# A change to a kernel

A Trainium2 kernel in raw Bass. Each change is traced through the code before it is run; then its result is given, and at the end why.

## The inputs

From the reference program:

~~~python
kernel_name = 'mk_decoder_preln_d1_seqx_r8_6a9439'
~~~

The reference program's inputs, by name, type and shape:

~~~text
x: float32 [4, 256, 128]
ctx_1024: float32 [4, 64, 128]
L0_attn_w_qkv: float32 [128, 384]
L0_attn_ln_w: float32 [128]
L0_attn_w_proj: float32 [128, 128]
L0_xattn_ln_gamma: float32 [128]
L0_xattn_ln_beta: float32 [128]
L0_xattn_w_q: float32 [128, 1024]
L0_xattn_w_kv: float32 [128, 2048]
L0_xattn_w_out: float32 [1024, 128]
L0_xattn_b_out: float32 [128]
L0_xattn_gate: float32 [1]
L0_ffn_router_w: float32 [16, 128]
L0_ffn_bias: float32 [16]
L0_ffn_gate_w: float32 [16, 128, 128]
L0_ffn_up_w: float32 [16, 128, 128]
L0_ffn_down_w: float32 [16, 128, 128]
L0_ffn_sh_gate_w: float32 [128, 256]
L0_ffn_sh_up_w: float32 [128, 256]
L0_ffn_sh_down_w: float32 [256, 128]
~~~

## The kernel

This version passes the check below. Parts that the changes do not touch are left out, as marked.

~~~python
from contextlib import ExitStack
import concourse.bass as bass
from concourse import mybir
F32 = mybir.dt.float32
F32R = mybir.dt.float32r
ALU = mybir.AluOpType
ACT = mybir.ActivationFunctionType
AX = mybir.AxisListType
P = 128
QUAD = 32
def decoder_layer(
    nc: bass.Bass,
# ... lines 13 to 33 left out
):
    B, T, D = x_in.shape
    NT = B * T // P
    TPB = T // P
    LS = 32
    HD = 8
    H1 = D // HD
# ... lines 41 to 43 left out
    VA = HR * (HD + 1)
    CTX = ctx_in.shape[1]
    INNER = w_q.shape[1]
    DH = 64
    H2 = INNER // DH
    NPAIR = H2 // 2
    E, _, F = gate_w.shape
    NSH = sh_gate_w.shape[1] // F
    NE = E + NSH
    NGRP = 4
    EPG = E // NGRP
    TOPK = 4
    CHUNK = 512
    NCH = B * T // CHUNK
    TPC = CHUNK // P
    RING = 4
# ... lines 60 to 62 left out
    assert D == P and F == P and CTX == 64 and HR == 4 and NR * QUAD == P and LS == QUAD
    with ExitStack() as ctx:
# ... lines 65 to 68 left out
        wide = ctx.enter_context(nc.psum_tensor("banks", [P, 8, 512], F32))
        bank = [wide[:, i, :] for i in range(8)]
        wqkv_sb = sb("wqkv_sb", [P, 3 * D])
        wproj_sb = sb("wproj_sb", [P, D])
        wq_sb = sb("wq_sb", [P, INNER])
        wkv_sb = sb("wkv_sb", [P, 2 * INNER])
        wout_sb = sb("wout_sb", [P, NPAIR, D])
# ... lines 76 to 78 left out
        row = sb("row", [1, D])
        rowb = sb("rowb", [P, E + 1])
        rw_sb = sb("rw_sb", [E, D])
        rwT = sb("rwT", [P, E])
        ctx_sb = sb("ctx_sb", [P, 2, D])
        gu_w = sb("gu_w", [P, RING, 2, F])
        gu_hi = sb("gu_hi", [P, RING, 2, F], F32R)
        gu_lo = sb("gu_lo", [P, RING, 2, F], F32R)
        dn_w = sb("dn_w", [P, NE, D])
# ... lines 88 to 94 left out
        x = sb("x", [P, NT, D])
# ... lines 96 to 100 left out
        xn2 = sb("xn2", [P, NT, D])
        xn3 = sb("xn3", [P, 2, D])
        act = sb("act", [P, 4, CHUNK])
        xn1 = act[:, 0:2, :].rearrange("p a (b d) -> p (a b) d", d=D)
        xnT = act[:, 2:4, :].rearrange("p a (b q) -> p (a b) q", q=2 * P)
        sq = sb("sq", [P, 2, 2, 2, D])
# ... lines 107 to 109 left out
        q_raw = sb("q_raw", [P, B, 2, D])
        kn = sb("kn", [P, B, 2, D])
# ... lines 112 to 122 left out
        wqT = sb("wqT", [P, NPAIR, D])
        kv_sb = sb("kv_sb", [P, NPAIR, 2, B * CTX])
        qk_fold = sb("qk_fold", [P, B, H2, CTX])
        vo_fold = sb("vo_fold", [P, NPAIR, B, D])
# ... lines 127 to 133 left out
        x3T = sb("x3T", [P, 2, P])
        x3hi = sb("x3hi", [P, NT * P], F32R)
        x3lo = sb("x3lo", [P, NT * P], F32R)
        eneg = sb("eneg", [P, NT, E])
        score = sb("score", [P, NT, E])
        biased = sb("biased", [P, NT, E])
        r_a = sb("r_a", [P, NT, E])
        r_b = sb("r_b", [P, NT, E])
        r_c = sb("r_c", [P, NT, E])
# ... lines 143 to 151 left out
        combine = sb("combine", [P, NT, E])
        zero_col = sb("zero_col", [P, 2])
        keep = sb("keep", [P, NT, E])
# ... lines 155 to 168 left out
        gu_l = [sem(f"gu_loaded{i}") for i in range(RING)]
        dn_l = sem("dn_loaded")
# ... lines 171 to 225 left out
        p2T_s = sem("p2_transposed")
        p2Tc_s = sem("p2T_copied")
        o2_s = sem("out2")
        res2_s = sem("residual2")
        wsplit_hi = sem("w_hi")
        wsplit_lo = sem("w_lo")
        x3T_s = sem("x3T_copied")
        x3hi_s = sem("x3hi")
        x3lo_s = sem("x3lo")
        lg_s = sem("logits")
        eneg_s = sem("exp_logits")
        route = sem("route_step")
        comb_s = sem("combine_ready")
        h_s = sem("h_done")
        u_s = sem("u_done")
        sil_s = sem("silu_done")
        g_s = sem("act_done")
        y_s = sem("down_done")
        acc_s = sem("accumulated")
        XA = [bank[n] for n in (0, 1, 6, 7)]
        XB = [bank[n] for n in (2, 3, 4, 5)]
        PV, P1T = bank[4], bank[5]
        FOLD = 6
# ... lines 249 to 261 stand in the diff
            0: ([("kv", 2)], [("kv", 3)]),
            1: ([("A", 0)], [("kv", 4)]),
            2: ([("kv", 5)], [("A", 1)]),
            3: ([("kv", 6)], [("A", 2)]),
            4: ([("kv", 7)], [("A", 3)]),
            5: ([("VW", 0)], []),
            6: ([("VW", 1)], [("x2", 0)]),
            7: ([("VW", 2)], [("x2", 1)]),
            8: ([("VW", 3)], [("x2", 2)]),
            9: ([("rw", 0)], []),
            10: ([("x2", 3)], []),
        }
        units = units_before + [u for i in sorted(units_at) for us in units_at[i] for u in us]
        unit_no = {u: n for n, u in enumerate(units)}
        STEPS = 2 * NT + 3
        def fold_banks(u):
            if u[0] == "ctx":
                return {7}
            if u[0] == "wq":
                return {4, 5}
            if u[0] == "kv":
                return {2 + u[1] if u[1] < 2 else FOLD + u[1] % 2}
            if u[0] in ("x2", "rw"):
# ... lines 285 to 293 left out
        def _(sp):
            xt = x_in.rearrange("b (n p) d -> b p n d", p=P)
            def load_expert(e, slot):
                ed = bass.ds(e, 1)
                sp.dma_start(gu_w[:, slot, 0, :], gate_w[ed].rearrange("e d f -> (e d) f")).then_inc(gu_l[slot], 16)
                sp.dma_start(gu_w[:, slot, 1, :], up_w[ed].rearrange("e d f -> (e d) f")).then_inc(gu_l[slot], 16)
# ... lines 300 to 307 left out
            sp.dma_start(rowb[:, E:E + 1], gate.partition_broadcast(P)).then_inc(rowb_l, 16)
            sp.dma_start(rowb[:, 0:E], router_bias.partition_broadcast(P)).then_inc(rowb_l, 16)
# ... lines 310 to 315 left out
            for n in range(NSH):
                sp.dma_start(gu_w[:, n, 0, :], sh_gate_w[:, n * F:(n + 1) * F]).then_inc(gu_l[n], 16)
                sp.dma_start(gu_w[:, n, 1, :], sh_up_w[:, n * F:(n + 1) * F]).then_inc(gu_l[n], 16)
            for e in range(RING - NSH):
                load_expert(e, NSH + e)
            sp.dma_start(dn_w[:, 0:NSH, :], sh_down_w.rearrange("(e f) d -> f e d", f=F)).then_inc(dn_l, 16)
            sp.dma_start(dn_w[:, NSH:NE, :], down_w.rearrange("e f d -> f e d")).then_inc(dn_l, 16)
            with sp.Fori(0, TURNS - 1) as it:
                for m in range(RING):
                    sp.wait_ge(wsplit_lo, it * RING + (m + 1))
                    load_expert(it * RING + (RING - NSH + m), m)
            for n in range(TURNS * RING, NE):
                sp.wait_ge(wsplit_lo, n - RING + 1)
                load_expert(n - NSH, n % RING)
            ot = out.rearrange("b (n p) d -> (b n) p d", p=P)
            for t in range(NT):
                sp.wait_ge(acc_s, NT * E + t + 1)
# ... lines 333 to 339 left out
        def _(pool):
            def norm_scale(n, t, scale, eps):
                pool.wait_ge(mv_s[n], t + 1)
                pool.tensor_scalar(ve[:, n, t, :], mv[:, n, t, 1:2], scale, eps, ALU.mult, ALU.add).then_inc(ve_s[n], 1)
# ... lines 344 to 376 left out
            def rms(p):
                pool.wait_ge(ss_s, p + 1)
                pool.tensor_scalar(ms[:, p, :], ss[:, p, :], 1.0 / D, RMS_EPS, ALU.mult, ALU.add).then_inc(ms_s, 1)
# ... lines 380 to 400 left out
            def split_weights(n, slot, turn):
                pool.wait_ge(gu_l[slot], turn * 32 + 32)
                pool.tensor_tensor(gu_hi[:, slot, :, :], gu_w[:, slot, :, :],
                                   zero_col[:, :].unsqueeze(2).to_broadcast([P, 2, F]), ALU.add).then_inc(wsplit_hi, 1)
                pool.wait_ge(wsplit_hi, n + 1)
                pool.tensor_tensor(gu_lo[:, slot, :, :], gu_w[:, slot, :, :], gu_hi[:, slot, :, :].bitcast(F32),
                                   ALU.subtract).then_inc(wsplit_lo, 1)
            norm_scale_pair(0)
            norm_scale_pair(1)
            norm_scale_pair(2)
            rms(0)
            norm_scale_pair(3)
            rms(1)
            causal_mask()
            rms(2)
            value_ones()
            rms(3)
            late_constants()
            for i in range(STEPS):
                if 2 <= i < NT + 2:
                    norm_scale(1, i - 2, 1.0 + LN_EPS, LN_EPS * LN_EPS)
                    norm_apply(1, i - 2, xn2[:, i - 2, :])
                if 3 <= i < 3 + RING:
                    split_weights(i - 3, i - 3, 0)
                if i == NT:
                    norm_p2(pool, 0)
                if NT + 3 <= i < 2 * NT + 3:
                    norm_scale(2, i - NT - 3, 1.0, LN_EPS)
                    norm_apply(2, i - NT - 3, xn3[:, (i - NT - 3) % 2, :])
                if NT + 2 <= i < 2 * NT:
                    norm_p2(pool, i - NT - 1)
# ... lines 432 to 438 stand in the diff
                split_weights(n, n % RING, n // RING)
        @block.scalar
        def _(sc):
            def copy_xnT(p):
                sc.wait_ge(xT_s[0], p + 1)
                sc.copy(xnT[:, p, :], XA[p][:, 0:2 * P]).then_inc(xnT_s, 1)
            def square(p):
                sc.wait_ge(qk_s, p + 1)
                if p >= 2:
                    sc.wait_ge(ss_s, p - 1)
                sc.activation(sq[:, p % 2, :, :, :].rearrange("p a n d -> p (a n d)"), XB[p], ACT.Square).then_inc(sq_s, 1)
            def copy_q(p):
                sc.copy(q_raw[:, p, :, :], XB[p].rearrange("p (a n d) -> p a n d", a=2, n=2)[:, :, 0, :]).then_inc(q_s, 1)
            def copy_qT(p):
                sc.wait_ge(qTp_s, p + 1)
                sc.copy(qT[:, p, :], XA[p][:, 0:2 * P]).then_inc(qT_s, 1)
            def copy_v(p):
                sc.wait_ge(v_s, p + 1)
                if p == 0:
                    sc.wait_ge(vbd_zero, 2)
                for h in range(HR):
                    hs = slice(QUAD * h, QUAD * (h + 1))
                    last = sc.copy(vbd[hs, 2 * p:2 * p + 2, :, :, h, 0:HD].rearrange("p t g r d -> p (t g r) d"),
                                   XA[p][hs, 2 * P:4 * P].rearrange("p (c d) -> p c d", d=HD))
                last.then_inc(vbd_s, 1)
            def gate_tanh():
                sc.wait_ge(rowb_l, 32)
                sc.activation(tgate[:, :], rowb[:, E:E + 1], ACT.Tanh).then_inc(tg_r, 1)
            def exp1(t):
# ... lines 468 to 470 left out
                sc.activation(p1[:, t % 2, :], s1[:, t % 2, :, :].rearrange("p r k -> p (r k)"),
                              ACT.Exp).then_inc(p1_s, 1)
# ... lines 473 to 482 left out
            def copy_fold(u):
                kind, j = u
# ... lines 485 to 487 left out
                if kind == "ctx":
                    sc.copy(ctxT[:, :, :].rearrange("p b s -> p (b s)"), bank[7][:, 0:B * CTX]).then_inc(f_copied, 1)
                elif kind == "wq":
                    sc.activation(wqT[:, :, :].rearrange("p j d -> p (j d)"),
                                  wide[:, 4:6, :].rearrange("p n s -> p (n s)"), ACT.Copy,
                                  scale=float(DH) ** -0.5).then_inc(f_copied, 1)
                elif kind == "kv":
                    sc.copy(kv_sb[:, j, :, :].rearrange("p m s -> p (m s)"),
                            bank[min(fold_banks(u))]).then_inc(f_copied, 1)
                elif kind == "A":
                    sc.copy(qk_fold[:, :, 4 * j:4 * j + 4, :].rearrange("p b n s -> p n b s"),
                            both.rearrange("p (n b s) -> p n b s", n=4, b=B)).then_inc(f_copied, 1)
                elif kind == "x2":
                    if j == 0:
                        sc.wait_ge(small_l, 32)
                    sc.activation(xn2T[:, j, :], T1[:, XN2COL:XN2COL + 2 * P], ACT.Identity, scale=gamma_col[:, :],
                                  bias=beta_col[:, :]).then_inc(f_copied, 1)
                elif kind == "rw":
                    sc.copy(rwT[:, :], T1[:, RWCOL:RWCOL + E]).then_inc(f_copied, 1)
                else:
                    if j == 0:
                        sc.wait_ge(tg_r, 1)
                    sc.activation(vo_fold[:, 2 * j:2 * j + 2, :, :].rearrange("p j b d -> p (j b d)"), both, ACT.Copy,
                                  scale=tgate[:, :]).then_inc(f_copied, 1)
            def exp2(t):
                p = p2[:, t % 4, :, :].rearrange("p h k -> p (h k)")
                sc.wait_ge(sub2_s, t + 1)
                sc.activation(p, p, ACT.Exp).then_inc(p2_s, 1)
            def copy_p2T(t):
                for n in range(2):
                    sc.wait_ge(p2T_s, 2 * t + n + 1)
                    if t >= 1:
                        sc.wait_ge(o2_s, t)
                    sc.copy(p2T[:, 4 * n:4 * n + 4, :].rearrange("p j q -> p (j q)"), PT2[n]).then_inc(p2Tc_s, 1)
            def silu(k, j):
                sc.wait_ge(h_s, k + 1)
                if j >= 2:
                    sc.wait_ge(g_s, k - 1)
                sc.activation(sil[:, j % 2, :], bank[2 * (j % 2)], ACT.Silu).then_inc(sil_s, 1)
            def copy_x3T(t):
                sc.wait_ge(xT_s[2], t + 1)
                if t >= 2:
                    sc.wait_ge(x3lo_s, t - 1)
                    sc.wait_ge(lg_s, t - 1)
# ... lines 532 to 540 stand in the diff
            sc.copy(vbd[:, NT // 2:NT, :, :, :, :].rearrange("p t g r h d -> p (t g r h d)"),
                    zero_col[:, 0:1].to_broadcast([P, NT // 2 * NG * NR * VA])).then_inc(vbd_zero, 1)
            copy_xnT(0)
            copy_fold(("ctx", 0))
            square(0)
            copy_xnT(1)
            copy_q(0)
            copy_fold(("wq", 0))
            square(1)
            copy_qT(0)
            copy_xnT(2)
            copy_q(1)
            copy_v(0)
            square(2)
            copy_q(2)
            copy_qT(1)
            copy_fold(("kv", 0))
            copy_xnT(3)
            copy_v(1)
            square(3)
            copy_q(3)
            copy_qT(2)
            copy_fold(("kv", 1))
            copy_v(2)
            copy_qT(3)
            copy_v(3)
            for i in range(NT):
                if i >= 1:
                    copy_p1T(i - 1)
                for u in units_of(i, 0):
                    copy_fold(u)
                exp1(i)
                for u in units_of(i, 1):
                    copy_fold(u)
                if i >= 1:
                    copy_yT(i - 1)
                if i == 2:
                    gate_tanh()
            copy_p1T(NT - 1)
            exp2(0)
            for u in units_of(NT, 0) + units_of(NT, 1):
                copy_fold(u)
            copy_yT(NT - 1)
            for i in range(NT + 1, STEPS):
                for u in units_of(i, 0):
# ... lines 586 to 601 stand in the diff
                    silu(it * TURN + j, j)
        @block.vector
        def _(dve):
            def norm_stats(n, t):
                dve.wait_ge((res1_s, res2_s)[n - 1], t + 1)
                dve.bn_stats(stats[:, n, t % 2, :], x[:, t, :]).then_inc(bn_s[n], 1)
                dve.wait_ge(bn_s[n], t + 1)
                dve.bn_aggr(mv[:, n, t, :], stats[:, n, t % 2, :]).then_inc(mv_s[n], 1)
            def norm_stats_pair(p):
                dve.wait_ge(x_in_s[p], 32 if p == 0 else 16)
                for t in (2 * p, 2 * p + 1):
                    dve.bn_stats(stats1[:, t, :], x[:, t, :]).then_inc(bn_s[0], 1)
                for t in (2 * p, 2 * p + 1):
                    dve.wait_ge(bn_s[0], t + 1)
                    dve.bn_aggr(mv[:, 0, t, :], stats1[:, t, :]).then_inc(mv_s[0], 1)
            def norm_apply_pair(p):
                dve.wait_ge(rstd_s[0], p + 1)
                for t in (2 * p, 2 * p + 1):
                    dve.tensor_scalar(xn1[:, t, :], x[:, t, :], mv[:, 0, t, 0:1], rstd[:, 0, t, :],
                                      ALU.subtract, ALU.mult).then_inc(xn_s[0], 1)
            def sum_squares(p):
                dve.wait_ge(sq_s, p + 1)
                dve.tensor_reduce(ss[:, p, :], sq[:, p % 2, :, :, :].rearrange("p a n d -> p (a n) d"), AX.X,
                                  ALU.add).then_inc(ss_s, 1)
# ... lines 626 to 635 left out
            def normalize_k(p):
                dve.wait_ge(rqk_s, p + 1)
                dve.wait_ge(q_s, p + 1)
                dve.tensor_tensor(kn[:, p, :, :], XB[p].rearrange("p (a n d) -> p a n d", a=2, n=2)[:, :, 1, :],
                                  rqk[:, p, :, 1:2].to_broadcast([P, 2, D]), ALU.mult).then_inc(kn_s, 1)
# ... lines 641 to 692 left out
            def softmax2_sum(t):
                dve.wait_ge(p2_s, t + 1)
                dve.tensor_reduce(sum2[:, t % 2, :], p2[:, t % 4, :, :], AX.X, ALU.add).then_inc(sum2_s, 1)
                dve.wait_ge(sum2_s, t + 1)
                if t >= 2:
                    dve.wait_ge(pn2_s, t - 1)
                dve.reciprocal(rs2[:, t % 2, :], sum2[:, t % 2, :]).then_inc(rs2_s, 1)
                if t == NT - 1:
                    dve.wait_ge(pn2_s, t)
                    norm_p2(dve, t)
            def residual2(t):
                dve.wait_ge(o2_s, t + 1)
                dve.wait_ge(xn_s[1], t + 1)
                dve.tensor_tensor(x[:, t, :], OUT2[:, 0:D], x[:, t, :], ALU.add).then_inc(res2_s, 1)
            def split_x3(t):
                dve.wait_ge(x3hi_s, t + 1)
                dve.tensor_tensor(x3lo[:, t * P:(t + 1) * P], x3T[:, t % 2, :],
                                  x3hi[:, t * P:(t + 1) * P].bitcast(F32), ALU.subtract).then_inc(x3lo_s, 1)
            step = [0]
            def then(ins):
                step[0] += 1
                ins.then_inc(route, 1)
                dve.wait_ge(route, step[0])
            def views(ts):
# ... lines 717 to 723 stand in the diff
                dve.wait_ge(rowb_l, 32)
                then(dve.tensor_scalar(r_a[:, ts, :], eneg[:, ts, :], 1.0, None, ALU.add))
                then(dve.reciprocal(score[:, ts, :], r_a[:, ts, :]))
                then(dve.tensor_tensor(biased[:, ts, :], score[:, ts, :],
                                       rowb[:, 0:E].unsqueeze(1).to_broadcast(ev), ALU.add))
                pairs = biased[:, ts, :].rearrange("p t (g a b) -> p (t g) a b", g=NGRP, a=2)
                hi = r_p[:, ts, :, :].rearrange("p t g a -> p (t g) a")
                lo = r_q[:, ts, :, :].rearrange("p t g a -> p (t g) a")
                dve.tensor_tensor(hi, pairs[:, :, :, 0], pairs[:, :, :, 1], ALU.max).then_inc(route, 1)
                step[0] += 1
                then(dve.tensor_tensor(lo, pairs[:, :, :, 0], pairs[:, :, :, 1], ALU.min))
                dve.tensor_tensor(gmax, r_p[:, ts, :, 0], r_p[:, ts, :, 1], ALU.max).then_inc(route, 1)
                dve.tensor_tensor(gmin, r_p[:, ts, :, 0], r_p[:, ts, :, 1], ALU.min).then_inc(route, 1)
                step[0] += 2
                then(dve.tensor_tensor(lmax, r_q[:, ts, :, 0], r_q[:, ts, :, 1], ALU.max))
                then(dve.tensor_tensor(lmax, lmax, gmin, ALU.max))
                then(dve.tensor_tensor(gs, gmax, lmax, ALU.add))
            def choose_groups(ts):
                gmax, gmin, lmax, gs, rank, gsel = views(ts)
                n_tiles = ts.stop - ts.start
                gg = [P, n_tiles, NGRP, NGRP]
                other = gs.unsqueeze(2).to_broadcast(gg)
                own = gs.unsqueeze(3).to_broadcast(gg)
                dve.tensor_tensor(cmp_b[:, ts, :, :], other, own, ALU.is_gt).then_inc(route, 1)
# ... lines 748 to 759 left out
            def choose_experts(ts):
                for t in range(ts.start, ts.stop):
                    dve.max(top8[:, t, :], r_a[:, t, :]).then_inc(route, 1)
                step[0] += ts.stop - ts.start
                dve.wait_ge(route, step[0])
                ev = [P, ts.stop - ts.start, E]
                least = top8[:, ts, TOPK - 1:TOPK].to_broadcast(ev)
                dve.tensor_tensor(r_b[:, ts, :], r_a[:, ts, :], least, ALU.is_gt).then_inc(route, 1)
                step[0] += 1
                then(dve.tensor_tensor(biased[:, ts, :], r_a[:, ts, :], least, ALU.is_equal))
                dve.tensor_reduce(need[:, ts], r_b[:, ts, :], AX.X, ALU.add).then_inc(route, 1)
                step[0] += 1
                then(dve.tensor_tensor_scan(r_c[:, ts, :].rearrange("p t e -> p (t e)"),
                                            keep[:, ts, :].rearrange("p t e -> p (t e)"),
                                            biased[:, ts, :].rearrange("p t e -> p (t e)"), 0.0, ALU.mult, ALU.add))
                then(dve.tensor_tensor(r_c[:, ts, :], r_c[:, ts, :], need[:, ts].unsqueeze(2).to_broadcast(ev),
                                       ALU.add))
            def expert_weights(ts):
                ev = [P, ts.stop - ts.start, E]
# ... lines 779 to 786 left out
                dve.tensor_tensor(combine[:, ts, :], r_b[:, ts, :], wsum[:, ts].unsqueeze(2).to_broadcast(ev),
                                  ALU.mult).then_inc(comb_s, 1)
            def multiply(k, j):
                dve.wait_ge(sil_s, k + 1)
                dve.wait_ge(u_s, k + 1)
                if j >= 4:
                    dve.wait_ge(y_s, k - 3)
                dve.tensor_tensor(act[:, j % 4, :], sil[:, j % 2, :], bank[2 * (j % 2) + 1], ALU.mult).then_inc(g_s, 1)
            parts = (group_scores, choose_groups, choose_experts, expert_weights)
            early, late = slice(0, NT - 3), slice(NT - 3, NT)
# ... lines 797 to 817 left out
            build_kbd(3)
            for i in range(NT):
                mask1(i)
                if i >= 2:
                    residual1(i - 2)
                max1_sub(i)
                if i >= 1:
                    norm_y(i - 1)
                if i >= 2:
                    norm_stats(1, i - 2)
            softmax2_max(0)
            residual1(NT - 2)
            norm_stats(1, NT - 2)
            softmax2_sum(0)
            norm_y(NT - 1)
            softmax2_max(1)
            residual1(NT - 1)
            norm_stats(1, NT - 1)
            for i in range(NT + 2, STEPS):
                if NT + 3 <= i:
                    residual2(i - NT - 3)
                    norm_stats(2, i - NT - 3)
                if i < 2 * NT:
# ... lines 841 to 887 stand in the diff
                    accumulate(it * TURN + (j - 2), j - 2, it * RING + ((j - 2) // NCH - NSH))
            for k in range(NK - TURN + LEAD - PEEL, NK):
                multiply(k, k)
                accumulate(k - 2, k - 2, (k - 2) // NCH - NSH)
            for k in range(NK - 2, NK):
                accumulate(k, k, k // NCH - NSH)
        @block.tensor
        def _(pe):
            def keep_busy(times):
                for _ in range(times):
                    pe.transpose(T1[:, 0:P], ident[:, :], ident[:, :])
            def transpose_xn1(p):
                pe.wait_ge(xn_s[0], 2 * (p + 1))
                if p == 3:
                    pe.wait_ge(f_copied, unit_no[("ctx", 0)] + 1)
                for a in range(2):
                    last = pe.transpose(XA[p][:, a * P:(a + 1) * P], xn1[:, 2 * p + a, :], ident[:, :])
                last.then_inc(xT_s[0], 1)
            def project_qk(p):
                if p == 0:
                    pe.wait_ge(wqkv_l, 16)
                pe.wait_ge(xnT_s, p + 1)
                if p == 2:
                    pe.wait_ge(f_copied, unit_no[("wq", 0)] + 1)
                for a in range(2):
                    last = pe.matmul(XB[p][:, 2 * a * D:2 * (a + 1) * D], xnT[:, p, a * P:(a + 1) * P],
                                     wqkv_sb[:, 0:2 * D], start=True, stop=True)
                last.then_inc(qk_s, 1)
            def transpose_q(p):
                pe.wait_ge(q_s, p + 1)
                for a in range(2):
                    last = pe.transpose(XA[p][:, a * P:(a + 1) * P], q_raw[:, p, a, :], ident[:, :])
                last.then_inc(qTp_s, 1)
            def project_v(p):
                pe.wait_ge(qT_s, p + 1)
                for a in range(2):
                    for h in range(HR):
                        wv = wqkv_sb[:, 2 * D:3 * D].rearrange("p (r h d) -> p r h d", r=NR, h=HR)[:, :, h, :]
                        for g in range(NG):
                            tok = slice(a * P + LS * g, a * P + LS * (g + 1))
                            last = pe.matmul(XA[p][QUAD * h:QUAD * (h + 1), 2 * P + tok.start:2 * P + tok.stop],
                                             xnT[:, p, tok], wv, start=True, stop=True)
                last.then_inc(v_s, 1)
            def transpose_k(p):
                pe.wait_ge(kn_s, p + 1)
                for a in range(2):
                    last = pe.transpose(XB[p][:, a * P:(a + 1) * P], kn[:, p, a, :], ident[:, :])
                last.then_inc(kTp_s, 1)
            def transpose_xn3(t):
                pe.wait_ge(xn_s[2], t + 1)
# ... lines 938 to 944 stand in the diff
                if t == 0:
                    pe.wait_ge(vbd_s, 2)
                    pe.wait_ge(kbd_s, 4)
                    pe.wait_ge(f_copied, unit_no[("kv", 1)] + 1)
                if t == 2 * (t // 2):
                    pe.wait_ge(qT_s, t // 2 + 1)
                    pe.wait_ge(kbd_s, t + 2)
                if t >= 1:
                    pe.wait_ge(sm1_s, t)
                for g in range(NG):
                    for r in range(NR):
                        rows = slice(QUAD * r, QUAD * (r + 1))
                        last = pe.matmul(wide[QUAD * g:QUAD * (g + 1), r, 0:P],
                                         qT[rows, p, a * P + LS * g:a * P + LS * (g + 1)],
                                         kbd[rows, t, g, :, :].rearrange("p h k -> p (h k)"), start=True, stop=True)
                last.then_inc(S1_s, 1)
            def transpose_p1(t):
                pe.wait_ge(p1_s, t + 1)
                if t == 0:
                    pe.wait_ge(kbd_s, NT)
                else:
                    pe.wait_ge(p1Tc_s, t)
                for r in range(NR):
                    last = pe.transpose(P1T[:, r * P:(r + 1) * P], p1[:, t % 2, r * P:(r + 1) * P], ident[:, :])
                last.then_inc(p1T_s, 1)
            def values1(t):
# ... lines 971 to 977 left out
                for r in range(NR):
                    for g in range(NG):
                        last = pe.matmul(PV[QUAD * g:QUAD * (g + 1), r * VA:(r + 1) * VA],
                                         p1T[:, t % 2, r, LS * g:LS * (g + 1)],
                                         vbd[:, t, g, r, :, :].rearrange("p h d -> p (h d)"), start=True, stop=True)
                last.then_inc(y1_s, 1)
# ... lines 984 to 992 left out
            def fold(u):
                kind, j = u
                if copies_before(u):
                    pe.wait_ge(f_copied, copies_before(u))
                if kind == "ctx":
                    pe.wait_ge(ctx_l, 16)
                    for m in range(2):
                        last = pe.transpose(bank[7][:, m * P:(m + 1) * P], ctx_sb[:, m, :], ident[:, :])
                elif kind == "wq":
                    pe.wait_ge(wq_l, 16)
                    for m in range(NPAIR):
                        last = pe.transpose(bank[4 + m // 4][:, (m % 4) * P:(m % 4 + 1) * P],
                                            wq_sb[:, m * P:(m + 1) * P], ident[:, :])
                elif kind == "kv":
# ... lines 1007 to 1011 left out
                    for m in range(2):
                        last = pe.matmul(bank[min(fold_banks(u))][:, m * B * CTX:(m + 1) * B * CTX],
                                         wkv_sb[:, m * INNER + j * P:m * INNER + (j + 1) * P],
                                         ctxT[:, :, :].rearrange("p b s -> p (b s)"), start=True, stop=True)
                elif kind == "x2":
                    pe.wait_ge(xn_s[1], 2 * (j + 1))
                    for a in range(2):
                        last = pe.transpose(T1[:, XN2COL + a * P:XN2COL + (a + 1) * P], xn2[:, 2 * j + a, :], ident[:, :])
                elif kind == "rw":
                    pe.wait_ge(rw_l, 16)
                    last = pe.transpose(T1[:, RWCOL:RWCOL + E], rw_sb[:, :], ident[0:E, 0:E])
                elif kind == "A":
                    for pair, h, col in ((2 * j, 0, 0), (2 * j, 1, 1), (2 * j + 1, 0, 1), (2 * j + 1, 1, 0)):
                        hs = slice(DH * h, DH * (h + 1))
                        last = pe.matmul(bank[FOLD + h][:, col * B * CTX:(col + 1) * B * CTX], wqT[hs, pair, :],
                                         kv_sb[hs, pair, 0, :], start=True, stop=True)
                else:
                    if j == 0:
# ... lines 1030 to 1032 left out
                        pe.matmul(bank[FOLD][0:CTX, :], ones_row[:, :],
                                  row[:, :].unsqueeze(1).to_broadcast([1, B, D]), start=True, stop=False)
                    for b in range(B):
                        bs = slice(b * CTX, (b + 1) * CTX)
                        for pair, h, c in ((2 * j, 0, 0), (2 * j, 1, 1), (2 * j + 1, 0, 1), (2 * j + 1, 1, 0)):
                            hs = slice(DH * h, DH * (h + 1))
                            biased_rows = j == 0 and h == 0 and c == 0
                            last = pe.matmul(bank[FOLD + h][CTX * c:CTX * (c + 1), b * D:(b + 1) * D],
                                             kv_sb[hs, pair, 1, bs], wout_sb[hs, pair, :],
                                             start=not biased_rows, stop=not biased_rows or b == B - 1)
                last.then_inc(f_ready, 1)
            def scores2(t):
# ... lines 1045 to 1052 left out
                for n in range(2):
                    last = pe.matmul(wide[:, 2 * (t % 2) + n, :], xn2T[:, t // 2, t % 2 * P:(t % 2 + 1) * P], fold_b[:, n * 512:(n + 1) * 512],
                                     start=True, stop=True)
                last.then_inc(S2_s, 1)
            def transpose_p2(t):
                pe.wait_ge(pn2_s, t + 1)
                if t == 0:
                    pe.wait_ge(res1_s, NT)
                    pe.wait_ge(f_copied, unit_no[("VW", NPAIR // 2 - 1)] + 1)
                if t >= 1:
                    pe.wait_ge(p2Tc_s, 2 * t)
                for n in range(2):
                    for j in range(4):
                        m = 2 * (4 * n + j)
                        last = pe.transpose(PT2[n][:, j * P:(j + 1) * P],
                                            p2[:, t % 4, m:m + 2, :].rearrange("p h k -> p (h k)"), ident[:, :])
                    last.then_inc(p2T_s, 1)
            def output2(t, half_no):
                b = t // TPB
                pe.wait_ge(p2Tc_s, 2 * t + half_no + 1)
                if half_no == 0 and t >= 1:
                    pe.wait_ge(res2_s, t)
                for j in range(half_no * NPAIR // 2, (half_no + 1) * NPAIR // 2):
                    last = pe.matmul(OUT2[:, 0:D], p2T[:, j, :], vo_fold[:, j, b, :],
                                     start=(j == 0), stop=(j == NPAIR - 1))
                if half_no == 1:
# ... lines 1079 to 1090 stand in the diff
                if j >= 2:
                    pe.wait_ge(g_s, k - 1)
                cols = slice(c * CHUNK, (c + 1) * CHUNK)
                h, u = bank[2 * (j % 2)], bank[2 * (j % 2) + 1]
                pe.matmul(h, gu_lo[:, slot, 0, :], x3hi[:, cols], start=True, stop=False)
                pe.matmul(h, gu_hi[:, slot, 0, :], x3lo[:, cols], start=False, stop=False)
                pe.matmul(h, gu_hi[:, slot, 0, :], x3hi[:, cols], start=False, stop=True).then_inc(h_s, 1)
# ... lines 1098 to 1103 stand in the diff
            fold(("ctx", 0))
            project_qk(0)
            transpose_xn1(1)
            fold(("wq", 0))
            project_qk(1)
            transpose_q(0)
            transpose_xn1(2)
            transpose_k(0)
            project_v(0)
            project_qk(2)
            transpose_q(1)
            fold(("kv", 0))
            transpose_xn1(3)
            transpose_k(1)
            project_v(1)
            project_qk(3)
            transpose_q(2)
            fold(("kv", 1))
            transpose_k(2)
            project_v(2)
            transpose_q(3)
            scores1(0)
            transpose_k(3)
# ... lines 1127 to 1144 left out
            transpose_p1(NT - 1)
            project_out(NT - 2)
            scores2(1)
            for u in units_of(NT, 0):
                fold(u)
            values1(NT - 1)
            for u in units_of(NT, 1):
                fold(u)
            transpose_y(NT - 1)
            project_out(NT - 1)
            for u in units_of(NT + 1, 0):
                fold(u)
            scores2(2)
            for i in range(NT + 2, STEPS):
                if i + 1 < 2 * NT:
                    scores2(i + 1 - NT)
                for u in units_of(i, 0):
                    fold(u)
                if i < 2 * NT + 2:
                    transpose_p2(i - NT - 2)
                if NT + 3 <= i:
                    transpose_xn3(i - NT - 3)
                if i < 2 * NT + 2:
                    output2(i - NT - 2, 0)
# ... lines 1169 to 1202 stand in the diff
                    down(it * TURN + (j - 2), j - 2, it * RING + (j - 2) // NCH)
            for k in range(NK - TURN + LEAD - PEEL, NK):
                gate_up(k, k, k // NCH)
                down(k - 2, k - 2, (k - 2) // NCH)
            for k in range(NK - 2, NK):
                down(k, k, k // NCH)
_INS = ["x", "ctx_1024", "L0_attn_w_qkv", "L0_attn_ln_w", "L0_attn_w_proj", "L0_xattn_ln_gamma", "L0_xattn_ln_beta",
        "L0_xattn_w_q", "L0_xattn_w_kv", "L0_xattn_w_out", "L0_xattn_b_out", "L0_xattn_gate", "L0_ffn_router_w",
        "L0_ffn_bias", "L0_ffn_gate_w", "L0_ffn_up_w", "L0_ffn_down_w", "L0_ffn_sh_gate_w", "L0_ffn_sh_up_w",
        "L0_ffn_sh_down_w"]
def kernel(**inputs):
    import numpy as _np
    import concourse.bacc as _bacc
    from concourse import mybir as _mybir
    from concourse.bass_utils import run_bass_kernel_spmd as _run
    nc = _bacc.Bacc("TRN2", target_bir_lowering=False, num_devices=1)
    arrays, args = {}, []
    for name in _INS:
        a = _np.ascontiguousarray(inputs[name])
        arrays[f"in_{name}_dram"] = a
        args.append(nc.dram_tensor(f"in_{name}_dram", a.shape, _mybir.dt.from_np(a.dtype), kind="ExternalInput").ap())
    out = nc.dram_tensor("out_dram", inputs["x"].shape, F32, kind="ExternalOutput").ap()
    decoder_layer(nc, *args, out)
    r = _run(nc, [arrays], core_ids=[0])
    return r.results[0]["out_dram"]
~~~

## The check

Each version is built for the chip and then run in the instruction-level simulator with its race detector on. The run must end, and the outputs must be finite and agree with the reference within bounds. A version can fail by a data race, a semaphore race, a deadlock, NaN or inf, wrong values, a read of memory that it has not written, or a refusal by the build. The simulator fills memory that was never written with NaN and refuses most reads of bytes that still belong to an earlier tile. The race detector takes semaphore waits and drains, with what follows from them, as order. Queue order serves between TensorE's matmuls and transposes, except in the row-tile case below; on another engine it does not order a compute instruction's write after an earlier compute instruction's read, whatever the distance. It also counts as data races, when nothing orders them, two engines on one PSUM bank and 32-partition quadrant, reads included; two matmuls from different row tiles of one tiling mode into one bank and quadrant; and two Pool instructions in which different Q7 cores both read or both write the same 16 partitions, the cores being counted from each operand's start partition. A wait on an engine's compute instruction covers its earlier compute instructions. Most reads of SBUF or PSUM bytes last written under another tensor's name are refused, padding included.

## Change 1, to the kernel above

~~~diff
--- before.py
+++ after.py
@@ -249,13 +249,15 @@
         OUT2 = bank[4]
         PT2 = [bank[5], bank[6]]
         T1 = bank[7]
-        XN2COL, X3COL, LGCOL, RWCOL = 0, 2 * P, 3 * P, 3 * P + E
+        XN2COL, X3COL, LGCOL, RWCOL = 0, 2 * P, 3 * P, 3 * P
         YTCOL, PROJCOL = NR * VA, NR * VA + P
+        FIRST = [("sh", 0, 0), ("sh", 1, 0), ("ex", 0, 0), ("sh", 0, 1), ("sh", 1, 1), ("ex", 0, 1)]
         NK = NE * NCH
         PEEL = NSH * NCH
         TURN = RING * NCH
         TURNS = E // RING
         LEAD = PEEL + TURN // 2
+        SHARED = NSH * NCH
         ACC_LAG = PEEL * TPC - NT + (NCH - 1) * TPC
         units_before = [("ctx", 0), ("wq", 0), ("kv", 0), ("kv", 1)]
         units_at = {
@@ -432,7 +434,7 @@
             with pool.Fori(0, TURNS - 1) as it:
                 for m in range(RING):
                     n = it * RING + (RING + m)
-                    pool.wait_ge(u_s, it * TURN + max(NCH * (m + 1), NSH + 1))
+                    pool.wait_ge(u_s, it * TURN + (4, 5, 6, 8)[m])
                     split_weights(n, m, it + 1)
             for n in range(TURNS * RING, NE):
                 pool.wait_ge(u_s, NCH * (n - RING + 1))
@@ -532,9 +534,11 @@
                 sc.copy(x3T[:, t % 2, :], T1[:, X3COL:X3COL + P]).then_inc(x3T_s, 1)
                 sc.wait_ge(x3T_s, t + 1)
                 sc.copy(x3hi[:, t * P:(t + 1) * P], x3T[:, t % 2, :]).then_inc(x3hi_s, 1)
-            def exp_logits(t):
-                sc.wait_ge(lg_s, t + 1)
-                sc.activation(eneg[:, t, :], T1[:, LGCOL:LGCOL + E], ACT.Exp, scale=-1.0).then_inc(eneg_s, 1)
+            early, late = slice(0, NT - 3), slice(NT - 3, NT)
+            def exp_logits(ts):
+                sc.wait_ge(lg_s, ts.stop)
+                sc.activation(eneg[:, ts, :].rearrange("p t e -> p (t e)"), T1[:, LGCOL + ts.start * E:LGCOL + ts.stop * E],
+                              ACT.Exp, scale=-1.0).then_inc(eneg_s, 1)
             sc.dma_start(x[:, 1, :], x_in.rearrange("b (n p) d -> b p n d", p=P)[0][:, 1, :]).then_inc(x_in_s[0], 16)
             sc.dma_start(lnw_col[:, :], ln_w.rearrange("(p o) -> p o", o=1)).then_inc(lnw_l, 16)
             sc.wait_ge(zeroed, 1)
@@ -586,16 +590,20 @@
                     copy_fold(u)
                 if NT + 2 <= i < 2 * NT + 2:
                     copy_p2T(i - NT - 2)
-                if i == STEPS - 1:
-                    silu(0, 0)
-                    silu(1, 1)
                 if NT + 3 <= i:
                     copy_x3T(i - NT - 3)
                 if i < 2 * NT:
                     exp2(i - NT)
-                if NT + 3 <= i:
-                    exp_logits(i - NT - 3)
-            for k in range(2, PEEL):
+                if i == 2 * NT - 1:
+                    exp_logits(early)
+                if i == 2 * NT:
+                    silu(0, 0)
+                    silu(1, 1)
+                if i == 2 * NT + 1:
+                    silu(2, 2)
+            silu(3, 3)
+            exp_logits(late)
+            for k in range(4, PEEL):
                 silu(k, k)
             with sc.Fori(0, TURNS) as it:
                 for j in range(PEEL, PEEL + TURN):
@@ -717,7 +725,7 @@
                 return (r_g[:, n, ts, :] for n in range(6))
             by_group = "p t (g a) -> p t g a"
             def group_scores(ts):
-                dve.wait_ge(eneg_s, ts.stop)
+                dve.wait_ge(eneg_s, 1 if ts.start == 0 else 2)
                 gmax, gmin, lmax, gs, rank, gsel = views(ts)
                 ev = [P, ts.stop - ts.start, E]
                 dve.wait_ge(late_r, 2)
@@ -841,47 +849,50 @@
                     softmax2_max(i - NT)
                 if i < 2 * NT + 1:
                     softmax2_sum(i - NT - 1)
+                if i == 2 * NT + 1:
+                    multiply(0, 0)
+                if i == 2 * NT + 2:
+                    multiply(2, 2)
+                if NT + 3 <= i:
+                    split_x3(i - NT - 3)
                 if i == 2 * NT:
                     dve.wait_ge(zeroed, 7)
                     group_scores(early)
                 if i == 2 * NT + 1:
+                    multiply(1, 1)
                     choose_groups(early)
-                if i == STEPS - 1:
-                    multiply(0, 0)
-                if NT + 3 <= i:
-                    split_x3(i - NT - 3)
-                if i == 2 * NT + 1:
-                    choose_experts(early)
-            multiply(1, 1)
             def add_shared(c):
-                dve.wait_ge(y_s, (c + 1) * NSH)
-                dve.tensor_tensor(x[:, c * TPC:(c + 1) * TPC, :].rearrange("p t d -> p (t d)"), bank[4 + c],
+                dve.wait_ge(y_s, NSH if c == 0 else NSH + 1 + NSH)
+                dve.tensor_tensor(x[:, c * TPC:(c + 1) * TPC, :].rearrange("p t d -> p (t d)"), bank[5 + 2 * c],
                                   x[:, c * TPC:(c + 1) * TPC, :].rearrange("p t d -> p (t d)"),
                                   ALU.add).then_inc(acc_s, TPC)
             def accumulate(k, j, e):
-                c = j % NCH
+                c = FIRST[j][2] if j < len(FIRST) else j % NCH
+                no = 6 if j == 2 else 4 + (j + 3) % 4
                 dve.wait_ge(y_s, k + 1)
-                dve.wait_ge(acc_s, k * TPC - ACC_LAG)
+                dve.wait_ge(acc_s, {2: TPC, 5: 3 * TPC}.get(j, k * TPC - ACC_LAG))
                 for m in range(TPC):
                     t = c * TPC + m
-                    dve.scalar_tensor_tensor(out=x[:, t, :], in0=bank[4 + (j + 2) % 4][:, m * D:(m + 1) * D],
+                    dve.scalar_tensor_tensor(out=x[:, t, :], in0=bank[no][:, m * D:(m + 1) * D],
                                              scalar=combine[:, t, bass.ds(e, 1)], in1=x[:, t, :],
                                              op0=ALU.mult, op1=ALU.add).then_inc(acc_s, 1)
+            choose_experts(early)
+            multiply(3, 3)
             expert_weights(early)
-            multiply(2, 2)
+            dve.wait_ge(comb_s, 1)
+            add_shared(0)
+            multiply(4, 4)
+            accumulate(2, 2, 0)
             group_scores(late)
-            multiply(3, 3)
+            multiply(5, 5)
             choose_groups(late)
-            multiply(4, 4)
             choose_experts(late)
-            multiply(5, 5)
+            add_shared(1)
+            multiply(6, 6)
             expert_weights(late)
             dve.wait_ge(comb_s, 2)
-            for c in range(NCH):
-                add_shared(c)
-            for k in range(PEEL + 2, LEAD):
-                multiply(k, k)
-                accumulate(k - 2, k - 2, (k - 2) // NCH - NSH)
+            multiply(7, 7)
+            accumulate(5, 5, 0)
             with dve.Fori(0, TURNS - 1) as it:
                 for j in range(LEAD, LEAD + TURN):
                     multiply(it * TURN + j, j)
@@ -938,7 +949,9 @@
                 if t == 0:
                     pe.wait_ge(f_copied, len(units))
                 else:
-                    pe.wait_ge(eneg_s, t)
+                    pe.wait_ge(x3T_s, t)
+                if t == NT - 3:
+                    pe.wait_ge(eneg_s, 1)
                 pe.transpose(T1[:, X3COL:X3COL + P], xn3[:, t % 2, :], ident[:, :]).then_inc(xT_s[2], 1)
             def scores1(t):
                 p, a = t // 2, t % 2
@@ -1079,12 +1092,15 @@
                     last.then_inc(o2_s, 1)
             def logits(t):
                 pe.wait_ge(x3T_s, t + 1)
-                pe.matmul(T1[:, LGCOL:LGCOL + E], x3T[:, t % 2, :], rwT[:, :], start=True, stop=True).then_inc(lg_s, 1)
+                pe.matmul(T1[:, LGCOL + t * E:LGCOL + (t + 1) * E], x3T[:, t % 2, :], rwT[:, :], start=True, stop=True).then_inc(lg_s, 1)
             def gate_up(k, j, n):
-                c = j // NSH if j < PEEL else j % NCH
-                slot = j % NSH if j < PEEL else (j // NCH) % RING
+                if j < len(FIRST):
+                    kind, e, c = FIRST[j]
+                    slot = e if kind == "sh" else NSH + e
+                else:
+                    c, slot = j % NCH, (j // NCH) % RING
                 pe.wait_ge(wsplit_lo, n + 1)
-                if j == 0 or j == NSH:
+                if j == 0 or j == 3:
                     pe.wait_ge(x3lo_s, TPC * (c + 1))
                 if j < 2:
                     pe.wait_ge(sub2_s, NT - 1 + j)
@@ -1098,6 +1114,23 @@
                 pe.matmul(u, gu_lo[:, slot, 1, :], x3hi[:, cols], start=True, stop=False)
                 pe.matmul(u, gu_hi[:, slot, 1, :], x3lo[:, cols], start=False, stop=False)
                 pe.matmul(u, gu_hi[:, slot, 1, :], x3hi[:, cols], start=False, stop=True).then_inc(u_s, 1)
+            def down_first(k):
+                kind, e, c = FIRST[k]
+                pe.wait_ge(g_s, k + 1)
+                if k == 0:
+                    pe.wait_ge(dn_l, 32)
+                    pe.wait_ge(p2Tc_s, 2 * NT)
+                if k == 3:
+                    pe.wait_ge(eneg_s, 2)
+                if k == 5:
+                    pe.wait_ge(res2_s, NT)
+                no = {0: 5, 1: 5, 2: 6, 3: 7, 4: 7, 5: 4}[k]
+                for m in range(TPC):
+                    last = pe.matmul(bank[no][:, m * D:(m + 1) * D], act[:, k % 4, m * P:(m + 1) * P],
+                                     dn_w[:, e if kind == "sh" else NSH + e, :],
+                                     start=kind == "ex" or (e == 0 and m == 0),
+                                     stop=kind == "ex" or (e == NSH - 1 and m == TPC - 1))
+                last.then_inc(y_s, 1)
             pe.wait_ge(ident_r, 1)
             keep_busy(14)
             transpose_xn1(0)
@@ -1169,34 +1202,31 @@
                     output2(i - NT - 2, 1)
                 if NT + 3 <= i:
                     logits(i - NT - 3)
-                if i >= 2 * NT and i < 2 * NT + 2:
-                    gate_up(i - 2 * NT, i - 2 * NT, i - 2 * NT)
-            def down_shared(k):
-                n, c = k % NSH, k // NSH
-                pe.wait_ge(g_s, k + 1)
-                if k == 0:
-                    pe.wait_ge(dn_l, 32)
-                    pe.wait_ge(eneg_s, NT)
-                    pe.wait_ge(res2_s, NT)
-                for m in range(TPC):
-                    last = pe.matmul(bank[4 + c][:, m * D:(m + 1) * D], act[:, k, m * P:(m + 1) * P], dn_w[:, n, :],
-                                     start=(n == 0 and m == 0), stop=(n == NSH - 1 and m == TPC - 1))
-                last.then_inc(y_s, 1)
+                if i == 2 * NT - 2:
+                    gate_up(0, 0, 0)
+                if i == 2 * NT - 1:
+                    gate_up(1, 1, 1)
+                if i == 2 * NT + 1:
+                    gate_up(2, 2, NSH)
+                    down_first(0)
+                    down_first(1)
+                    down_first(2)
             def down(k, j, n):
                 pe.wait_ge(g_s, k + 1)
                 if j >= PEEL + 2:
                     pe.wait_ge(acc_s, k * TPC - ACC_LAG - 2 * TPC)
                 for m in range(TPC):
-                    last = pe.matmul(bank[4 + (j + 2) % 4][:, m * D:(m + 1) * D], act[:, j % 4, m * P:(m + 1) * P],
+                    last = pe.matmul(bank[4 + (j + 3) % 4][:, m * D:(m + 1) * D], act[:, j % 4, m * P:(m + 1) * P],
                                      dn_w[:, bass.ds(n, 1), :].rearrange("p o d -> p (o d)"), start=True, stop=True)
                 last.then_inc(y_s, 1)
-            for k in range(LEAD):
-                if k >= 2:
-                    gate_up(k, k, k % NSH if k < PEEL else k // NCH)
-                if 2 <= k < PEEL + 2:
-                    down_shared(k - 2)
-                if k >= PEEL + 2:
-                    down(k - 2, k - 2, (k - 2) // NCH)
+            for k in range(3, LEAD):
+                if k < len(FIRST):
+                    kind, e, c = FIRST[k]
+                    gate_up(k, k, e if kind == "sh" else NSH + e)
+                else:
+                    gate_up(k, k, k // NCH)
+                if 3 <= k - 2 < len(FIRST):
+                    down_first(k - 2)
             with pe.Fori(0, TURNS - 1) as it:
                 for j in range(LEAD, LEAD + TURN):
                     gate_up(it * TURN + j, j, it * RING + j // NCH)
~~~

### Trace

1. Hunks in order.
- Constants: RWCOL moves to 3P. FIRST (six entries) and SHARED are new.
- Pool: the weight-split waits on `u_s` become (4, 5, 6, 8).
- ACT: `exp_logits` works on a slice, with two `eneg_s` increments in all. The silu calls are placed earlier.
- DVE: `group_scores` waits 1 or 2. The placement of multiply, add_shared and accumulate changes, as do their banks (5, 7, 6, 4, then 4+(j+3)%4).
- PE `transpose_xn3`: waits `x3T_s`, and `eneg_s` at t=5.
- PE `logits`: own columns per tile. `gate_up` follows FIRST. `down_first` replaces `down_shared`. The down banks rotate, and the step placement changes.

2. Sizes. `q_raw[:, p]` with p to 3 and shape B gives B=4. `x` pairs give NT=8, so NCH=2 and TPC=4. `(g a b)` with a=2 and two b values gives E=16. NSH=2 follows from the tables, with NE=18, NK=36, PEEL=4, TURN=8, TURNS=4, LEAD=8, ACC_LAG=16-8+4=12 and STEPS=19. `early` is tiles 0..4, `late` 5..7.

3. T1 columns. Logits of tile 7 end at 384+128=512, exactly the bank. RWCOL=384 shares columns with logits. The rw copy is among the units, and `transpose_xn3(0)` waits `f_copied, len(units)` before any logits. Each logits matmul has start=True, which by the Trainium skill's PSUM page clears bits of the bank but not data, so earlier tiles' logits survive. `eneg[:, ts, :]` flattened is contiguous, 80 and 48 columns, matching the PSUM slice.

4. Can PE write bank 7 while ACT reads it? `copy_x3T(t)` reads after transpose t. `logits(t)` waits `x3T_s >= t+1`, and so does the next transpose, `transpose_xn3(t+1)`. `exp_logits(early)` waits lg_s 5. The next T1 writer is transpose_xn3(5), which has `eneg_s >= 1`. The late read waits lg_s 8. The next bank 7 writer is down_first(3), with `eneg_s >= 2`. No overlap.

5. gate_up placement.
- gate_up(0) closes PE step 14 and needs x3lo_s 4 and sub2_s 7. DVE step 14 does softmax2_max(6) and split_x3(3), and scores2(6) was issued in PE step 13. residual2(3) needs output2(3), also step 13.
- Banks 0,1 held S2 of tile 6, released by sub2_s 7. scores2(7) uses 2,3.
- gate_up(1) at step 15 needs sub2_s 8, which comes from softmax2_max(7) in DVE step 15. scores2(7) is already issued at step 14.

6. Steps 15 to 18 for a cycle.
- ACT 15: exp2(7), then exp_logits(early). logits(4) precedes gate_up(1) on PE.
- ACT 16: silu 0 and 1, both fed. DVE 16: group_scores(early) with eneg_s 1.
- PE 17: output2(7) and logits(6), then gate_up(2) needs g_s 1. DVE 17 does multiply(0) before split_x3(6), needing sil_s 1 and u_s 1, both available. ACT 17 copies x3T(6), then does silu(2).
- down_first(2) needs multiply(2), in DVE 18 behind residual2(7). That needs o2_s 8, issued earlier in PE 17. norm_stats(2,7) needs only x.
- PE 18 then transposes xn3(7), ACT copies it, and DVE splits it after multiply(2). Nothing closes a loop.

7. After the steps. gate_up(3) waits x3lo_s 8 and g_s 2, both reached. silu(3) needs h_s 4, and exp_logits(late) needs lg_s 8. PE order is gate_up 3, 4, 5, down 3, gate_up 6, down 4, gate_up 7, down 5.
- gate_up(5) needs g_s 4, and multiply(3) comes after choose_experts(early).
- multiply(4) needs y_s 1 and multiply(5) y_s 2.
- add_shared(1) needs y_s 5. down 4 needs gate_up(6), which needs g_s 5 from multiply(4), earlier in DVE order.
- multiply(7) needs y_s 4 and u_s 8. gate_up(7) needs g_s 6, already issued.
- accumulate(5) needs y_s 6 and down 5 needs g_s 6. All advance.
ACT does silu 0..3, `range(4, PEEL)` is empty, then 32 more: 36.

8. PSUM reuse for down. k=0,1 use bank 5 and k=2 bank 6; `p2Tc_s >= 16` covers ACT's PT2 reads. k=5 uses bank 4 with res2_s 8 covering residual2's read.
- acc_s: add_shared(0) gives 4, accumulate(2) 8, add_shared(1) 12, accumulate(5) 16, then 4 per k.
- down(6), bank 5, waits 24-12-8=4. down(7), bank 6, waits 8. down(8), bank 7, waits 12. down(9), bank 4, waits 16. down(10), bank 5, waits 20, which is accumulate(6). Each matches the reader of that bank.

9. Accumulation bits. Bank 5 gets start only at e=0, m=0. Later quarters find clear bits and overwrite, then e=1 adds. Bank 7 is the same for k=3 and 4; only gate_up(6) (banks 0,1) lies between. The ex matmuls have start=True and one contribution each.

10. The x chain. accumulate(2) waits acc_s 4, and accumulate(5) waits 12. accumulate(6) waits 12, above the 8 it needs. accumulate(7) waits 16, exactly accumulate(5). From k=8 the wait is the value after k-2. The final total is 16+30*4=136, and the store waits 128+t+1. add_shared writes x after norm_stats read it (`bn_s` waits), and Pool's read is ordered through xn3, x3lo and the gate_up chain. `combine`: tiles 0..3 lie in early, with comb_s 1 waited; comb_s 2 comes before accumulate(5).

11. Indices. FIRST gives expert 0 at k=2 and 5. k=6 has n=3, expert 1, c=0: down uses dn_w row 3 and accumulate uses e=3-2=1. Bank 4+(j+3)%4 agrees on both sides, and TURN is a multiple of 4, so the loop keeps it.

12. Weight slots. Slot 0 is last used by k=3 (u_s 4), slot 1 by k=4 (5), slot 2 by k=5 (6), slot 3 by k=7 (8): exact. For it=1, k=8,9 need 10 and the wait is 12. Slot 1 needs 12 with 13, slot 2 needs 14 with 14, slot 3 needs 16 with 16. The split for n=8 serves k=16, so the later waits do not stall PE for ever. The tail n=16 waits 26, covering k=25.

13. Ring buffers. multiply(j>=4) waits y_s k-3, so down of k-4 is done with act slot j%4. sil slot j%2 is guarded by g_s k-1, and gate_up banks by the same value. x3T slot reuse keeps its x3lo_s and lg_s waits.

14. Routing scratch. choose_experts(early) now follows later instructions, but the step count stays monotonic, and late slices are disjoint from early ones. The end of choose_groups is left out, and its order relative to choose_experts is unchanged.

15. Weighing. No fault was met. The riskiest new access is down_first(3) into bank 7 against exp_logits(late), closed by `pe.wait_ge(eneg_s, 2)`. Next is gate_up(0) moved ahead into step 14, closed by the sub2_s and x3lo_s waits. The forecast is that the version passes.

Verdict before the run: it passes the check (chance of passing: 88 in 100).

### Result

The version passed the check.

## Why change 1 passed

A near version deadlocked:

~~~text
DeadlockException: Deadlock detected!
simulate(): machine quiescent with 22 timeline(s) still parked — deadlock:
  Core 0: ACT waits for PE, PE waits for DVE, DVE waits for ACT.
  The program has branches, so an instruction said to be still to come may never run.
  Core 0: ACT is stuck at I-737 (EventSemaphore, just before kernel.py:534): xT2 (Sem151) is 7 and must be >= 8. PE I-2761 (Matmult, kernel.py:954) would add 1, but comes 5 instructions after I-2755, where PE is stuck.
[cut]
~~~

From that version to this one:

~~~diff
--- before.py
+++ after.py
@@ -852,4 +852,6 @@
                 if i == 2 * NT + 1:
                     multiply(0, 0)
+                if i == 2 * NT + 2:
+                    multiply(2, 2)
                 if NT + 3 <= i:
                     split_x3(i - NT - 3)
@@ -860,5 +862,4 @@
                     multiply(1, 1)
                     choose_groups(early)
-            multiply(2, 2)
             def add_shared(c):
                 dve.wait_ge(y_s, NSH if c == 0 else NSH + 1 + NSH)
~~~

The place that could most easily have broken is the DVE order at `i == 2 * NT + 2`. PE now issues `down_first(2)` at step 17, and its `pe.wait_ge(g_s, k + 1)` needs g_s 3, which only `multiply(2, 2)` raises. `transpose_xn3(7)` follows on PE in step 18. So `multiply(2, 2)` must not depend on that transpose.

This version places it before `split_x3(7)`. It needs sil_s 3 and u_s 3, from `silu(2, 2)` and `gate_up(2, 2, NSH)`, both of step 17. `residual2(7)`, ahead of it, needs o2_s 8, also issued by PE in step 17 before the wait.

The near version had `multiply(2, 2)` after the loop, behind `split_x3(7)`. That split needs x3hi_s 8, ACT's copy needs xT2 8, and the transpose stands behind `down_first(2)`. The message shows this ring: ACT stuck with xT2 at 7, needing 8 from PE I-2761, which comes after I-2755. Likely I-2755 is the g_s wait of `down_first(2)`; the cut text does not name it.

The deciding rule comes from the code and the message: an engine passes its waits in its own order, so no increment may sit behind a wait that needs it.

On a chip. No chip run of this version is shown, and a pass in the simulator leaves that open.

The trace in hindsight. The forecast was right. Step 6 decided it: "down_first(2) needs multiply(2), in DVE 18 behind residual2(7)", with o2_s 8 issued earlier in PE 17. It also named the order whose reversal deadlocked: "DVE splits it after multiply(2)", that is, `multiply(2, 2)` stands before `split_x3(7)`. Recounted: down(6) waits 24 - 12 - 8 = 4, down(10) waits 20, and acc_s ends at 16 + 30*4 = 136. Step 14 rests on the left-out end of `choose_groups`. Step 15 ranked the bank 7 write and the early `gate_up(0)` as riskiest, while the near run broke at the placement in step 6. The pass settles the doubt of step 14 for the simulator.

To carry over. When a down projection is moved ahead of a later transpose on TensorE, check that the multiply feeding it stands, in the Vector engine's order, before every wait that depends on that transpose.
